# A change to a kernel

A Trainium2 kernel in raw Bass. Each change is traced through the code before it is run; then its result is given, and at the end why.

## The inputs

From the reference program:

~~~python
kernel_name = 'mk_adaln_d1_jaxref_r8_edb1f9'
~~~

The reference program's inputs, by name, type and shape:

~~~text
L0_attn_x: float32 [1, 2048, 256]
L0_attn_A_log: float32 [256, 16]
L0_attn_D_param: float32 [256]
L0_attn_x_proj_w: float32 [160, 256]
L0_attn_dt_proj_w: float32 [256, 128]
L0_attn_dt_proj_b: float32 [256]
L0_ffn_gate_w: float32 [704, 256]
L0_ffn_up_w: float32 [704, 256]
L0_ffn_down_w: float32 [256, 704]
L0_ffn_gate_s: float32 [704]
L0_ffn_up_s: float32 [704]
L0_ffn_down_s: float32 [256]
L0_c: float32 [1, 256]
L0_wmod: float32 [256, 1536]
~~~

## The kernel

This version passes the check below. Parts that the changes do not touch are left out, as marked.

~~~python
import concourse.bass as bass
import concourse.mybir as mybir
from contextlib import ExitStack
F32 = mybir.dt.float32
ALU = mybir.AluOpType
ACT = mybir.ActivationFunctionType
P = 128
T = 2048
D = 256
HALVES = D // P
N = 16
R = 128
INTER = 704
FULL = INTER // P
REST = INTER - FULL * P
EPS = 1e-5
EXP_CAP = 1e17
CHUNK = [256, 512, 512, 512, 256]
NCH = len(CHUNK)
TOK0 = [sum(CHUNK[:c]) for c in range(NCH)]
NBLK = [s // P for s in CHUNK]
BLK0 = [t // P for t in TOK0]
NPAIR = [b // 2 for b in NBLK]
PAIR0 = [b // 2 for b in BLK0]
COL_ALOG = 0
COL_D = COL_ALOG + HALVES * N
COL_DTB = COL_D + HALVES
COL_GS = COL_DTB + HALVES
COL_US = COL_GS + FULL + 1
COL_C = COL_US + FULL
NPACK = COL_C + HALVES
PLAN = {
    "vector": {
        0: ["L hdn3", "L hdn4", "K stats"], 1: ["K nmr"], 2: ["F stats"], 3: ["L out0", "F nmr"], 5: ["L out1"],
        8: ["F cap"], 9: ["F delta"], 12: ["F dterm", "K hdn5"], 13: ["K hdn0"], 14: ["K hdn1"], 15: ["K hdn2"],
    },
    "gpsimd": {0: ["K rstd"], 2: ["F rstd"]},
    "scalar": {
        2: ["K xn"], 3: ["K h2", "K gate0"], 4: ["K gate1", "F xn"], 5: ["F hmod"],
        6: ["F dt", "K gate2"], 7: ["F bT"], 8: ["F exp"], 9: ["F ln", "K gate3"],
# ... lines 41 to 47 left out
    },
    "sync": {0: ["B 1"], 3: ["L out0"], 4: ["B 2"], 5: ["L out1"], 7: ["F bT"], 8: ["B 3"], 12: ["B 4"]},
}
FIRST_F = -1
LAST = NCH + 1
def side_tasks(engine, step, slot):
    for task in PLAN[engine].get(slot, []):
        kind, name = task.split(" ")
        chunk = {"F": step + 1, "K": step - 1, "L": step - 2}.get(kind, step)
        if 0 <= chunk < NCH:
            if name in ("down2", "down3", "out1") and NBLK[chunk] < 4:
                continue
            yield kind, name, chunk
def bank_uses():
    order = ["mod"]
    for step in range(FIRST_F, LAST + 1):
        for slot in range(N):
            for kind, name, c in side_tasks("tensor", step, slot):
                key = f"{kind} {name}".replace("L", "K")
                if key in ("F xT", "F z", "K h2T"):
                    order += [(key, c, h) for h in range(HALVES)]
                elif key == "F dterm":
                    order += [(key, c, q) for q in range(NPAIR[c])]
                elif name[:4] == "down":
                    blk = int(name[-1])
                    if blk % 2 == 0:
                        order.append(("K down", c, blk // 2))
                else:
                    order.append((key, c, 0))
        if step == FIRST_F:
            order.append("gb row")
    return {use: i for i, use in enumerate(order)}
def adaln_block(nc, x, wmod, pack, down_s, xprojT, dtprojT, gateT, upT, downT, out):
    USE = bank_uses()
    SIDE = 3
    RING_HT = 3
    RING_DRIVE = 3
    RING_B = 2
    GROUP = 4
    MAXC = max(CHUNK)
    ctx = ExitStack()
    with ctx:
        def sb(name, shape):
            return ctx.enter_context(nc.sbuf_tensor(name, shape, F32))
        def bank(name):
            return ctx.enter_context(nc.psum_tensor(name, [P, 512], F32))
        def sem(name):
            return ctx.enter_context(nc.semaphore(name))
        pack_sb = sb("pack_sb", [P, NPACK])
        xproj_sb = sb("xproj_sb", [P, HALVES, R + 2 * N])
        dtproj_sb = sb("dtproj_sb", [P, D])
        gate_sb = sb("gate_sb", [P, HALVES, INTER])
        up_sb = sb("up_sb", [P, HALVES, INTER])
        mixed_sb = sb("mixed_sb", [P, HALVES, 2 * REST])
        down_sb = sb("down_sb", [P, FULL + 1, D])
        gbds = sb("gbds", [P, D])
        ident = sb("ident", [P, P])
        A = sb("A", [P, HALVES * N])
        sigc = sb("sigc", [P, HALVES])
        silc = sb("silc", [P, HALVES])
        silc_wide = sb("silc_wide", [P, HALVES, P])
        mod = sb("mod", [P, 12])
# ... lines 110 to 116 left out
        resid = sb("resid", [P, T // P, D])
        stats = {k: sb(f"stats_{k}", [P, 4, 6]) for k in "FK"}
        meanvar = {k: sb(f"meanvar_{k}", [P, 4, 2]) for k in "FK"}
        vareps = {k: sb(f"vareps_{k}", [P, 4]) for k in "FK"}
        rstd = {k: sb(f"rstd_{k}", [P, 4]) for k in "FK"}
        nmr = {k: sb(f"nmr_{k}", [P, 4]) for k in "FK"}
# ... lines 123 to 126 left out
        C_sb = sb("C_sb", [P, 2, 4, N])
        splus = sb("splus", [P, HALVES, MAXC])
        delta = sb("delta", [P, 2, HALVES, MAXC])
        u = sb("u", [P, 2, HALVES, MAXC])
        brow = [sb(f"brow{i}", [P, GROUP, MAXC]) for i in range(RING_B)]
        drive = [sb(f"drive{i}", [P, HALVES, MAXC]) for i in range(RING_DRIVE)]
        state = sb("state", [P, N, HALVES, MAXC])
        wmod_sb = state[:, N - 3:N, :, :].rearrange("p n h t -> p (n h t)").rearrange("p (k e) -> p k e", k=HALVES)
        h2 = sb("h2", [P, HALVES, MAXC])
        gates = sb("gates", [P, 2, FULL + 1, MAXC])
        up5 = sb("up5", [P, MAXC])
        bT_dram = nc.dram_tensor("bT_dram", (N, T), F32, kind="Internal").ap()
        decay = [bank(f"decay{i}") for i in range(2)]
        stateT = [bank(f"stateT{i}") for i in range(RING_HT)]
# ... lines 141 to 145 left out
        ffn_loaded = sem("ffn_loaded")
# ... lines 147 to 156 left out
        side_full = [sem(f"side_full{i}") for i in range(SIDE)]
        side_free = [sem(f"side_free{i}") for i in range(SIDE)]
        decay_ready = sem("decay_ready")
        drive_ready = sem("drive_ready")
        scan_done = sem("scan_done")
        stateT_ready = sem("stateT_ready")
        acc_done = sem("acc_done")
        brow_loaded = [sem(f"brow_loaded{i}") for i in range(RING_B)]
        bT_stored = sem("bT_stored")
# ... lines 166 to 177 left out
        out_stored = sem("out_stored")
        def upto_scan(c, n, h):
            return (c * N + n) * HALVES + h + 1
        def upto_drive(c, n):
            return c * N + n + 1
        def pair_no(c, n, q):
            return PAIR0[c] * N + n * NPAIR[c] + q
        def upto_acc(c, n, b):
            return BLK0[c] * N + n * NBLK[c] + b + 1
        def last_of_pair(number):
            return 2 * (number + 1)
        def side_bank(use):
            return side[USE[use] % SIDE], USE[use] % SIDE, USE[use] // SIDE
        def emptied(use):
            return side_free[USE[use] % SIDE], USE[use] // SIDE + 1
        block = ctx.enter_context(nc.Block())
        steps = range(FIRST_F, LAST + 1)
# ... lines 195 to 197 left out
        def _(sp):
            def load_x(c):
                b0, b1 = BLK0[c], BLK0[c] + NBLK[c]
                sp.dma_start(resid[:, b0:b1, :], x_dram[:, b0:b1, :]).then_inc(x_loaded[c], 16)
            def load_brow(group):
                c, g = divmod(group, N // GROUP)
                if g == 0:
                    sp.wait_ge(bT_stored, 16 * (c + 1))
                if group >= RING_B:
                    sp.wait_ge(drive_ready, GROUP * (group - RING_B + 1))
                rows = bT_dram[g * GROUP:(g + 1) * GROUP, TOK0[c]:TOK0[c] + CHUNK[c]]
                sp.dma_start(brow[group % RING_B][:, :, 0:CHUNK[c]], rows.partition_broadcast(P))\
                  .then_inc(brow_loaded[group % RING_B], 16)
# ... lines 211 to 215 left out
            for step in steps:
# ... lines 217 to 233 left out
                if step == FIRST_F:
                    load_brow(0)
            sp.wait_ge(out_stored, 16 * sum(NPAIR))
        @block.gpsimd
        def _(pool):
            nc.gpsimd.memset(ident[:, :], 0.0).then_inc(ident_ready, 1)
            nc.gpsimd.memset(minus_half[:, :], -0.5).then_inc(minus_half_ready, 1)
            pool.wait_ge(ident_ready, 1)
            nc.gpsimd.affine_select(out=ident[:, :], in_=ident[:, :], compare_op=ALU.not_equal, fill=1.0,
                                    base=0, pattern=[[-1, P]], channel_multiplier=1).then_inc(ident_ready, 1)
            pool.wait_ge(minus_half_ready, 1)
            def side_work(kind, name, c):
                nb = NBLK[c]
                if name == "rstd":
                    pool.wait_ge(meanvar_ready[kind], c + 1)
                    nc.gpsimd.tensor_scalar(vareps[kind][:, 0:nb], meanvar[kind][:, 0:nb, 1], EPS, 1.0,
                                            ALU.add, ALU.mult).then_inc(vareps_ready[kind], 1)
                    pool.wait_ge(vareps_ready[kind], c + 1)
                    nc.gpsimd.tensor_tensor(rstd[kind][:, 0:nb], vareps[kind][:, 0:nb], minus_half[:, 0:nb],
                                            ALU.pow).then_inc(rstd_ready[kind], 1)
            for step in steps:
                if step == 0:
                    pool.wait_ge(down_loaded, 48)
                    pool.wait_ge(mod_steps, 5)
                    nc.gpsimd.tensor_tensor(down_sb[:, 0:FULL, :], down_sb[:, 0:FULL, :],
                                            gbds[:, :].unsqueeze(1).to_broadcast([P, FULL, D]),
                                            ALU.mult).then_inc(down_scaled, 1)
                    pool.wait_ge(down_scaled, 1)
                    nc.gpsimd.tensor_tensor(down_sb[REST:P, FULL, :], down_sb[REST:P, FULL, :],
                                            gbds[REST:P, :], ALU.mult).then_inc(down_scaled, 1)
                    pool.wait_ge(down_scaled, 2)
                for n in range(N):
                    if 0 <= step < NCH:
                        c, S, j = step, CHUNK[step], step * N + n
                        if n == 0:
                            pool.wait_ge(u_ready, c + 1)
                        if n % GROUP == 0:
                            group = j // GROUP
                            pool.wait_ge(brow_loaded[group % RING_B], 16 * (group // RING_B + 1))
                        if j >= RING_DRIVE:
                            pool.wait_ge(scan_done, HALVES * (j - RING_DRIVE + 1))
                        b = brow[(j // GROUP) % RING_B][:, n % GROUP, 0:S]
                        nc.gpsimd.tensor_tensor(drive[j % RING_DRIVE][:, :, 0:S], u[:, c % 2, :, 0:S],
                                                b.unsqueeze(1).to_broadcast([P, HALVES, S]),
                                                ALU.mult).then_inc(drive_ready, 1)
                    for task in side_tasks("gpsimd", step, n):
                        side_work(*task)
        @block.scalar
        def _(act):
            act.dma_start(pack_sb[:, :], pack).then_inc(pack_loaded, 16)
            wmod_v = wmod.rearrange("(k p) e -> p k e", p=P)
            act.dma_start(wmod_sb[:, :, 0:3 * D], wmod_v[:, :, 0:3 * D]).then_inc(wmod_loaded, 16)
            act.dma_start(wmod_sb[:, :, 3 * D:], wmod_v[:, :, 3 * D:]).then_inc(wmod_loaded, 16)
            act.dma_start(gate_sb[:, :, :], gateT.rearrange("(k p) i -> p k i", p=P)).then_inc(ffn_loaded, 16)
            act.dma_start(up_sb[:, :, :], upT.rearrange("(k p) i -> p k i", p=P)).then_inc(ffn_loaded, 16)
            for w, at in ((gateT, 0), (upT, REST)):
                act.dma_start(mixed_sb[:, :, at:at + REST],
                              w.rearrange("(k p) i -> p k i", p=P)[:, :, FULL * P:]).then_inc(ffn_loaded, 16)
            act.dma_start(gbds[:, :], down_s.partition_broadcast(P)).then_inc(down_loaded, 16)
            act.dma_start(down_sb[:, 0:FULL, :],
                          downT[0:FULL * P, :].rearrange("(j p) d -> p j d", p=P)).then_inc(down_loaded, 16)
            act.dma_start(down_sb[REST:P, FULL, :], downT[FULL * P:, :]).then_inc(down_loaded, 16)
            nc.scalar.preload_act_table_set("natural_log_exp_and_others")
            act.wait_ge(pack_loaded, 16)
            nc.scalar.activation(sigc[:, :], pack_sb[:, COL_C:COL_C + HALVES], ACT.Exp, scale=-1.0)\
              .then_inc(expc_ready, 1)
            nc.scalar.activation(A[:, :], pack_sb[:, COL_ALOG:COL_ALOG + HALVES * N], ACT.Exp)\
              .then_inc(A_exp_ready, 1)
            def side_work(kind, name, c):
# ... lines 303 to 309 left out
                elif name in ("hmod", "h2"):
                    if name == "hmod":
                        to, key, at = hmod, "F xT", 0
                        act.wait_ge(mod_steps, 2)
                        if c:
                            act.wait_ge(u_ready, c)
                            act.wait_ge(*emptied(("F dterm", c - 1, NPAIR[c - 1] - 1)))
                    else:
                        to, key, at = h2, "K h2T", 6
                    for h in range(HALVES):
                        src, i, k = side_bank((key, c, h))
                        act.wait_ge(side_full[i], k + 1)
                        nc.scalar.activation(to[:, h, 0:S], src[:, 0:S], ACT.Identity,
                                             scale=mod[:, at + 2 + h:at + 3 + h],
                                             bias=mod[:, at + h:at + h + 1]).then_inc(side_free[i], 1)
                elif kind == "F" and name in ("dt", "bT", "c"):
                    src, i, k = side_bank((f"F {name}", c, 0))
                    if name == "bT" and c:
                        act.wait_ge(bT_stored, 16 * c)
                    act.wait_ge(side_full[i], k + 1)
                    if name == "dt":
                        to, src = dt_sb[:, 0:S], src[:, 0:S]
# ... lines 332 to 363 left out
                elif name == "silu":
                    for j in range(FULL):
                        act.wait_ge(*emptied((f"K gate{j}", c, 0)))
                    act.wait_ge(*emptied(("K mixed", c, 0)))
                    nc.scalar.activation(gates[:, c % 2, 0:FULL, 0:S], gates[:, c % 2, 0:FULL, 0:S], ACT.Silu)
                    nc.scalar.activation(gates[REST:P, c % 2, FULL, 0:S], gates[REST:P, c % 2, FULL, 0:S], ACT.Silu)\
                      .then_inc(silu_ready, 1)
                    nc.scalar.preload_act_table_set("natural_log_exp_and_others")
            for step in steps:
                if step == 0:
                    act.wait_ge(A_ready, 1)
                for n in range(N):
                    if 0 <= step < NCH:
                        c, S = step, CHUNK[step]
                        if n == 0:
                            act.wait_ge(*emptied(("F z", c, HALVES - 1)))
                        for h in range(HALVES):
                            i = upto_scan(c, n, h) - 1
                            if i >= 2:
                                act.wait_ge(scan_done, i - 1)
                            nc.scalar.activation(decay[i % 2][:, 0:S], delta[:, c % 2, h, 0:S], ACT.Exp,
                                                 scale=A[:, h * N + n:h * N + n + 1]).then_inc(decay_ready, 1)
                    for task in side_tasks("scalar", step, n):
                        side_work(*task)
        @block.vector
        def _(dve):
            dve.wait_ge(expc_ready, 1)
            nc.vector.tensor_scalar(sigc[:, :], sigc[:, :], 1.0, None, ALU.add).then_inc(silc_steps, 1)
            dve.wait_ge(silc_steps, 1)
            nc.vector.reciprocal(sigc[:, :], sigc[:, :]).then_inc(silc_steps, 1)
            dve.wait_ge(silc_steps, 2)
            nc.vector.tensor_tensor(silc[:, :], sigc[:, :], pack_sb[:, COL_C:COL_C + HALVES], ALU.mult)\
# ... lines 396 to 398 left out
              .then_inc(silc_steps, 1)
            dve.wait_ge(A_exp_ready, 1)
            nc.vector.tensor_scalar(A[:, :], A[:, :], -1.0, None, ALU.mult).then_inc(A_ready, 1)
            def ln_stats(kind, c):
                for b in range(NBLK[c]):
                    ins = nc.vector.bn_stats(stats[kind][:, b, :], resid[:, BLK0[c] + b, :])
                ins.then_inc(stats_ready[kind], 1)
                dve.wait_ge(stats_ready[kind], c + 1)
                for b in range(NBLK[c]):
                    ins = nc.vector.bn_aggr(meanvar[kind][:, b, :], stats[kind][:, b, :])
                ins.then_inc(meanvar_ready[kind], 1)
            def side_work(kind, name, c):
                S, nb = CHUNK[c], NBLK[c]
                if name == "stats":
                    if kind == "F":
                        dve.wait_ge(x_loaded[c], 16)
                    else:
                        dve.wait_ge(acc_done, upto_acc(c, N - 1, nb - 1))
                    ln_stats(kind, c)
                elif name == "nmr":
                    dve.wait_ge(rstd_ready[kind], c + 1)
                    nc.vector.scalar_tensor_tensor(nmr[kind][:, 0:nb], meanvar[kind][:, 0:nb, 0], -1.0,
                                                   rstd[kind][:, 0:nb], ALU.mult, ALU.mult)\
# ... lines 422 to 463 left out
                elif name[:3] == "out":
# ... lines 465 to 468 left out
                    nc.vector.tensor_tensor(resid[:, b:b + 2, :], resid[:, b:b + 2, :],
                                            src[:, :].rearrange("p (b d) -> p b d", b=2), ALU.add)\
                      .then_inc(side_free[i], 1)
            def add_state(c, n):
                for b in range(NBLK[c]):
                    number = pair_no(c, n, b // 2)
                    if b % 2 == 0:
                        dve.wait_ge(stateT_ready, number + 1)
                    if n:
                        dve.wait_ge(acc_done, upto_acc(c, n - 1, b))
                    elif b == 0:
                        dve.wait_ge(*emptied(("F c", c, 0)))
                        dve.wait_ge(*emptied(("F dterm", c, NPAIR[c] - 1)))
                    row = resid[:, BLK0[c] + b, :]
                    nc.vector.scalar_tensor_tensor(row, stateT[number % RING_HT][:, (b % 2) * D:(b % 2 + 1) * D],
                                                   C_sb[:, c % 2, b, n:n + 1], row, ALU.mult, ALU.add)\
                      .then_inc(acc_done, 1)
            clamp_count = [0]
            def clamp_gate(sign, to, gate, read=None):
                def link(ins):
                    clamp_count[0] += 1
                    ins.then_inc(clamp_steps, 1)
                    dve.wait_ge(clamp_steps, clamp_count[0])
# ... lines 492 to 500 left out
            def setup_mod():
                src, i, k = side_bank("mod")
                dve.wait_ge(side_full[i], k + 1)
                nc.vector.tensor_copy(mod[:, :], src[:, 0:12]).then_inc(side_free[i], 1)
                dve.wait_ge(side_free[i], k + 1)
                nc.vector.tensor_scalar(mod[:, 2:4], mod[:, 2:4], 1.0, None, ALU.add).then_inc(mod_steps, 1)
                nc.vector.tensor_scalar(mod[:, 8:10], mod[:, 8:10], 1.0, None, ALU.add).then_inc(mod_steps, 1)
                clamp_gate(sgn, ga, mod[:, 4:6])
                nc.vector.tensor_tensor(gaD[:, :], ga[:, :], pack_sb[:, COL_D:COL_D + HALVES], ALU.mult)\
                  .then_inc(mod_steps, 1)
                dve.wait_ge(mod_steps, 3)
                dve.wait_ge(ident_ready, 2)
                for h in range(HALVES):
                    ins = nc.vector.tensor_scalar(diag_gaD[:, h, :], ident[:, :], gaD[:, h:h + 1], None, ALU.mult)
                ins.then_inc(mod_steps, 1)
            def setup_gb():
                src, i, k = side_bank("gb row")
                dve.wait_ge(side_full[i], k + 1)
                clamp_gate(row_sgn, row_abs, src[:, 0:D], side_free[i])
                dve.wait_ge(down_loaded, 48)
                nc.vector.tensor_tensor(gbds[:, :], gbds[:, :], row_abs[:, :], ALU.mult).then_inc(mod_steps, 1)
            for step in steps:
                for n in range(N):
                    if 0 <= step < NCH:
                        c, S = step, CHUNK[step]
                        for h in range(HALVES):
                            i = upto_scan(c, n, h) - 1
                            dve.wait_ge(decay_ready, i + 1)
                            if h == 0:
                                dve.wait_ge(drive_ready, upto_drive(c, n))
                            before = state[:, n, h, CHUNK[c - 1] - 1:CHUNK[c - 1]] if c else 0.0
                            nc.vector.tensor_tensor_scan(state[:, n, h, 0:S], decay[i % 2][:, 0:S],
                                                         drive[(c * N + n) % RING_DRIVE][:, h, 0:S], before,
                                                         ALU.mult, ALU.add).then_inc(scan_done, 1)
                        if n:
                            add_state(c, n - 1)
                        elif c:
                            add_state(c - 1, N - 1)
                    elif step == NCH and n == 0:
                        add_state(NCH - 1, N - 1)
                    for task in side_tasks("vector", step, n):
                        side_work(*task)
                    if step == FIRST_F and n == 3:
                        setup_mod()
                if step == FIRST_F:
                    setup_gb()
        @block.tensor
        def _(pe):
            def take(use):
                to, i, k = side_bank(use)
                if k:
                    pe.wait_ge(side_free[i], k)
                return to, side_full[i]
            pe.wait_ge(wmod_loaded, 32)
            pe.wait_ge(silc_steps, 4)
            to, full = take("mod")
            for col in range(12):
                for k in range(HALVES):
                    ins = nc.tensor.matmul(to[:, col:col + 1], wmod_sb[:, k, col * P:(col + 1) * P],
                                           silc[:, k:k + 1], start=k == 0, stop=k == HALVES - 1)
            ins.then_inc(full, 1)
            pe.wait_ge(ident_ready, 2)
            def product(use, S, M, weights, data):
                to, full = take(use)
                for k in range(HALVES):
                    ins = nc.tensor.matmul(to[0:M, 0:S], weights(k), data(k), start=k == 0, stop=k == HALVES - 1)
                ins.then_inc(full, 1)
            def side_work(kind, name, c):
                S, nb = CHUNK[c], NBLK[c]
                if name in ("xT", "h2T"):
                    pe.wait_ge(xn_ready[kind], c + 1)
                    for h in range(HALVES):
                        to, full = take((f"{kind} {name}", c, h))
# ... lines 574 to 597 left out
                elif name == "dterm":
                    pe.wait_ge(mod_steps, 4)
                    for q in range(NPAIR[c]):
                        to, full = take(("F dterm", c, q))
                        for b in range(2):
                            for h in range(HALVES):
                                ins = nc.tensor.matmul(to[:, b * D + h * P:b * D + (h + 1) * P],
                                                       hmod[:, h, (2 * q + b) * P:(2 * q + b + 1) * P],
                                                       diag_gaD[:, h, :], start=True, stop=True)
                        ins.then_inc(full, 1)
                elif name[:4] == "gate" or name[:2] == "up":
                    w, j = (gate_sb, int(name[4:])) if name[0] == "g" else (up_sb, int(name[2:]))
                    pe.wait_ge(ffn_loaded, 64)
                    pe.wait_ge(*emptied(("K h2T", c, HALVES - 1)))
                    product((f"K {name}", c, 0), S, P, lambda k: w[:, k, j * P:(j + 1) * P],
                            lambda k: h2[:, k, 0:S])
                elif name == "mixed":
                    product(("K mixed", c, 0), S, P, lambda k: mixed_sb[:, k, :], lambda k: h2[:, k, 0:S])
                elif name[:4] == "down":
                    b = int(name[4:])
                    if b == 0:
                        pe.wait_ge(down_scaled, 2)
                        pe.wait_ge(*emptied((f"K up{FULL - 1}", c, 0)))
                        pe.wait_ge(hdn5_ready, c + 1)
                    to, i, k = side_bank(("K down", c, b // 2))
                    if b % 2 == 0 and k:
# ... lines 624 to 629 left out
                                           start=False, stop=True)
                    if b % 2:
                        ins.then_inc(side_full[i], 1)
            for step in steps:
                for n in range(N):
                    if 0 <= step < NCH:
                        c = step
                        pe.wait_ge(scan_done, upto_scan(c, n, HALVES - 1))
                        for q in range(NPAIR[c]):
                            number = pair_no(c, n, q)
                            if number >= RING_HT:
                                pe.wait_ge(acc_done, last_of_pair(number - RING_HT))
                            to = stateT[number % RING_HT]
                            for b in range(2):
                                for h in range(HALVES):
                                    ins = nc.tensor.transpose(
                                        to[:, b * D + h * P:b * D + (h + 1) * P],
                                        state[:, n, h, (2 * q + b) * P:(2 * q + b + 1) * P], ident[:, :])
                            ins.then_inc(stateT_ready, 1)
                    for task in side_tasks("tensor", step, n):
                        side_work(*task)
                if step == FIRST_F:
                    to, full = take("gb row")
                    for k in range(HALVES):
                        ins = nc.tensor.matmul(to[:, 0:D], silc_wide[:, k, :], wmod_sb[:, k, 5 * D:6 * D],
                                               start=k == 0, stop=k == HALVES - 1)
                    ins.then_inc(full, 1)
def kernel(L0_attn_x, L0_attn_A_log, L0_attn_D_param, L0_attn_x_proj_w, L0_attn_dt_proj_w, L0_attn_dt_proj_b,
           L0_ffn_gate_w, L0_ffn_up_w, L0_ffn_down_w, L0_ffn_gate_s, L0_ffn_up_s, L0_ffn_down_s, L0_c, L0_wmod):
    import numpy as np
    import concourse.bacc as bacc
    from concourse.bass_utils import run_bass_kernel_spmd
    def cols(v):
        return np.asarray(v).reshape(-1, P).T
    gate_s, up_s = np.asarray(L0_ffn_gate_s), np.asarray(L0_ffn_up_s)
    whole = FULL * P
    pack = np.concatenate([
        np.asarray(L0_attn_A_log).reshape(HALVES, P, N).transpose(1, 0, 2).reshape(P, HALVES * N),
        cols(L0_attn_D_param), cols(L0_attn_dt_proj_b),
        cols(gate_s[:whole]), np.concatenate([gate_s[whole:], up_s[whole:]])[:, None], cols(up_s[:whole]),
        cols(np.asarray(L0_c)[0]),
    ], axis=1)
    arrays = {
        "x": np.asarray(L0_attn_x)[0],
        "wmod": np.asarray(L0_wmod),
        "pack": pack,
        "down_s": np.asarray(L0_ffn_down_s),
        "xprojT": np.asarray(L0_attn_x_proj_w).T,
        "dtprojT": np.asarray(L0_attn_dt_proj_w).T,
        "gateT": np.asarray(L0_ffn_gate_w).T,
        "upT": np.asarray(L0_ffn_up_w).T,
        "downT": np.asarray(L0_ffn_down_w).T,
    }
    arrays = {k: np.ascontiguousarray(v) for k, v in arrays.items()}
    nc = bacc.Bacc("TRN2", target_bir_lowering=False, num_devices=1)
    args = [nc.dram_tensor(f"in_{k}", v.shape, mybir.dt.from_np(v.dtype), kind="ExternalInput").ap()
            for k, v in arrays.items()]
    out = nc.dram_tensor("out_0", (T, D), F32, kind="ExternalOutput").ap()
    adaln_block(nc, *args, out)
    r = run_bass_kernel_spmd(nc, [{f"in_{k}": v for k, v in arrays.items()}], core_ids=[0])
    return r.results[0]["out_0"].reshape(1, T, D)
~~~

## The check

Each version is built for the chip and then run in the instruction-level simulator with its race detector on. The run must end, and the outputs must be finite and agree with the reference within bounds. A version can fail by a data race, a semaphore race, a deadlock, NaN or inf, wrong values, a read of memory that it has not written, or a refusal by the build. The simulator fills memory that was never written with NaN and refuses most reads of bytes that still belong to an earlier tile. The race detector takes semaphore waits and drains, with what follows from them, as order. Queue order serves between TensorE's matmuls and transposes, except in the row-tile case below; on another engine it does not order a compute instruction's write after an earlier compute instruction's read, whatever the distance. It also counts as data races, when nothing orders them, two engines on one PSUM bank and 32-partition quadrant, reads included; two matmuls from different row tiles of one tiling mode into one bank and quadrant; and two Pool instructions in which different Q7 cores both read or both write the same 16 partitions, the cores being counted from each operand's start partition. A wait on an engine's compute instruction covers its earlier compute instructions. Most reads of SBUF or PSUM bytes last written under another tensor's name are refused, padding included.

## Change 1, to the kernel above

~~~diff
--- before.py
+++ after.py
@@ -2,6 +2,8 @@
 import concourse.mybir as mybir
 from contextlib import ExitStack
 F32 = mybir.dt.float32
+F32R = mybir.dt.float32r
+I32 = mybir.dt.int32
 ALU = mybir.AluOpType
 ACT = mybir.ActivationFunctionType
 P = 128
@@ -31,10 +33,10 @@
 NPACK = COL_C + HALVES
 PLAN = {
     "vector": {
-        0: ["L hdn3", "L hdn4", "K stats"], 1: ["K nmr"], 2: ["F stats"], 3: ["L out0", "F nmr"], 5: ["L out1"],
+        0: ["L hdn3", "L hdn4", "K acc2", "K stats"], 1: ["K nmr"], 2: ["F stats"], 3: ["L out0", "F nmr"], 5: ["L out1"],
         8: ["F cap"], 9: ["F delta"], 12: ["F dterm", "K hdn5"], 13: ["K hdn0"], 14: ["K hdn1"], 15: ["K hdn2"],
     },
-    "gpsimd": {0: ["K rstd"], 2: ["F rstd"]},
+    "gpsimd": {0: ["K rstd"], 2: ["F rstd"], 3: ["K lo"]},
     "scalar": {
         2: ["K xn"], 3: ["K h2", "K gate0"], 4: ["K gate1", "F xn"], 5: ["F hmod"],
         6: ["F dt", "K gate2"], 7: ["F bT"], 8: ["F exp"], 9: ["F ln", "K gate3"],
@@ -48,6 +50,10 @@
     },
     "sync": {0: ["B 1"], 3: ["L out0"], 4: ["B 2"], 5: ["L out1"], 7: ["F bT"], 8: ["B 3"], 12: ["B 4"]},
 }
+ACT_STATES = [0, 4, 8, 12]
+KEEP_LAG = 3
+MUL_LAG = 1
+SUM_LAG = 3
 FIRST_F = -1
 LAST = NCH + 1
 def side_tasks(engine, step, slot):
@@ -58,6 +64,9 @@
             if name in ("down2", "down3", "out1") and NBLK[chunk] < 4:
                 continue
             yield kind, name, chunk
+def lagged(step, slot, lag):
+    j = step * N + slot - lag
+    return [divmod(j, N)] if 0 <= j < NCH * N else []
 def bank_uses():
     order = ["mod"]
     for step in range(FIRST_F, LAST + 1):
@@ -76,29 +85,34 @@
                     order.append((key, c, 0))
         if step == FIRST_F:
             order.append("gb row")
+        if step == 0:
+            order.append("same")
     return {use: i for i, use in enumerate(order)}
 def adaln_block(nc, x, wmod, pack, down_s, xprojT, dtprojT, gateT, upT, downT, out):
     USE = bank_uses()
     SIDE = 3
     RING_HT = 3
-    RING_DRIVE = 3
+    RING_STATE = 5
     RING_B = 2
     GROUP = 4
     MAXC = max(CHUNK)
     ctx = ExitStack()
     with ctx:
-        def sb(name, shape):
-            return ctx.enter_context(nc.sbuf_tensor(name, shape, F32))
+        def sb(name, shape, dtype=F32):
+            return ctx.enter_context(nc.sbuf_tensor(name, shape, dtype))
         def bank(name):
             return ctx.enter_context(nc.psum_tensor(name, [P, 512], F32))
         def sem(name):
             return ctx.enter_context(nc.semaphore(name))
+        wmod_sb = sb("wmod_sb", [P, HALVES, 6 * D])
         pack_sb = sb("pack_sb", [P, NPACK])
         xproj_sb = sb("xproj_sb", [P, HALVES, R + 2 * N])
         dtproj_sb = sb("dtproj_sb", [P, D])
-        gate_sb = sb("gate_sb", [P, HALVES, INTER])
-        up_sb = sb("up_sb", [P, HALVES, INTER])
-        mixed_sb = sb("mixed_sb", [P, HALVES, 2 * REST])
+        ffn_sb = sb("ffn_sb", [P, HALVES, 2 * INTER])
+        ffn_hi = sb("ffn_hi", [P, HALVES, 2 * INTER], F32R)
+        same = sb("same", [P, 1])
+        ones = sb("ones", [P, 1])
+        needs_full = sb("needs_full", [1, 1], I32)
         down_sb = sb("down_sb", [P, FULL + 1, D])
         gbds = sb("gbds", [P, D])
         ident = sb("ident", [P, P])
@@ -129,10 +143,13 @@
         delta = sb("delta", [P, 2, HALVES, MAXC])
         u = sb("u", [P, 2, HALVES, MAXC])
         brow = [sb(f"brow{i}", [P, GROUP, MAXC]) for i in range(RING_B)]
-        drive = [sb(f"drive{i}", [P, HALVES, MAXC]) for i in range(RING_DRIVE)]
-        state = sb("state", [P, N, HALVES, MAXC])
-        wmod_sb = state[:, N - 3:N, :, :].rearrange("p n h t -> p (n h t)").rearrange("p (k e) -> p k e", k=HALVES)
+        state = [sb(f"state{i}", [P, HALVES, MAXC]) for i in range(RING_STATE)]
+        last = sb("last", [P, N, HALVES])
+        acc2 = sb("acc2", [P, 4, D])
+        prod = [sb(f"prod{i}", [P, 4, D]) for i in range(2)]
         h2 = sb("h2", [P, HALVES, MAXC])
+        h2_hi = sb("h2_hi", [P, HALVES, MAXC], F32R)
+        h2_lo = sb("h2_lo", [P, HALVES, MAXC], F32R)
         gates = sb("gates", [P, 2, FULL + 1, MAXC])
         up5 = sb("up5", [P, MAXC])
         bT_dram = nc.dram_tensor("bT_dram", (N, T), F32, kind="Internal").ap()
@@ -159,6 +176,14 @@
         decay_ready = sem("decay_ready")
         drive_ready = sem("drive_ready")
         scan_done = sem("scan_done")
+        last_kept = sem("last_kept")
+        prod_ready = sem("prod_ready")
+        acc2_ready = sem("acc2_ready")
+        acc2_added = sem("acc2_added")
+        h2_lo_ready = sem("h2_lo_ready")
+        ffn_hi_ready = sem("ffn_hi_ready")
+        same_steps = sem("same_steps")
+        ones_ready = sem("ones_ready")
         stateT_ready = sem("stateT_ready")
         acc_done = sem("acc_done")
         brow_loaded = [sem(f"brow_loaded{i}") for i in range(RING_B)]
@@ -182,10 +207,19 @@
             return c * N + n + 1
         def pair_no(c, n, q):
             return PAIR0[c] * N + n * NPAIR[c] + q
+        def dve_states(n):
+            return n + 1 - sum(m <= n for m in ACT_STATES)
         def upto_acc(c, n, b):
-            return BLK0[c] * N + n * NBLK[c] + b + 1
-        def last_of_pair(number):
-            return 2 * (number + 1)
+            return BLK0[c] * dve_states(N - 1) + (dve_states(n) - 1) * NBLK[c] + b + 1
+        def upto_prod(c, n, q=-1):
+            return PAIR0[c] * len(ACT_STATES) + ACT_STATES.index(n) * NPAIR[c] + q % NPAIR[c] + 1
+        def upto_acc2(c, n):
+            return c * (len(ACT_STATES) - 1) + ACT_STATES.index(n)
+        def pair_read(c, n, q):
+            if n in ACT_STATES:
+                return prod_ready, upto_prod(c, n, q)
+            return acc_done, upto_acc(c, n, 2 * q + 1)
+        PAIRS = [(c, n, q) for c in range(NCH) for n in range(N) for q in range(NPAIR[c])]
         def side_bank(use):
             return side[USE[use] % SIDE], USE[use] % SIDE, USE[use] // SIDE
         def emptied(use):
@@ -242,15 +276,32 @@
             nc.gpsimd.affine_select(out=ident[:, :], in_=ident[:, :], compare_op=ALU.not_equal, fill=1.0,
                                     base=0, pattern=[[-1, P]], channel_multiplier=1).then_inc(ident_ready, 1)
             pool.wait_ge(minus_half_ready, 1)
+            nc.gpsimd.memset(ones[:, :], 1.0).then_inc(ones_ready, 1)
             def side_work(kind, name, c):
-                nb = NBLK[c]
-                if name == "rstd":
+                nb, S = NBLK[c], CHUNK[c]
+                if name == "lo":
+                    pool.wait_ge(*emptied(("K h2T", c, HALVES - 1)))
+                    nc.gpsimd.tensor_tensor(h2_lo[:, :, 0:S], h2[:, :, 0:S], h2_hi[:, :, 0:S].bitcast(F32),
+                                            ALU.subtract).then_inc(h2_lo_ready, 1)
+                elif name == "rstd":
                     pool.wait_ge(meanvar_ready[kind], c + 1)
                     nc.gpsimd.tensor_scalar(vareps[kind][:, 0:nb], meanvar[kind][:, 0:nb, 1], EPS, 1.0,
                                             ALU.add, ALU.mult).then_inc(vareps_ready[kind], 1)
                     pool.wait_ge(vareps_ready[kind], c + 1)
                     nc.gpsimd.tensor_tensor(rstd[kind][:, 0:nb], vareps[kind][:, 0:nb], minus_half[:, 0:nb],
                                             ALU.pow).then_inc(rstd_ready[kind], 1)
+            def keep_last(c, n):
+                pool.wait_ge(scan_done, upto_scan(c, n, HALVES - 1))
+                nc.gpsimd.tensor_copy(last[:, n, :], state[(c * N + n) % RING_STATE][:, :, CHUNK[c] - 1])\
+                  .then_inc(last_kept, 1)
+            def add_product(c, n):
+                m, nb = ACT_STATES.index(n), NBLK[c]
+                if m:
+                    pool.wait_ge(prod_ready, upto_prod(c, n))
+                    if m > 1:
+                        pool.wait_ge(acc2_ready, upto_acc2(c, ACT_STATES[m - 1]))
+                    nc.gpsimd.tensor_tensor(acc2[:, 0:nb, :], acc2[:, 0:nb, :], prod[m % 2][:, 0:nb, :],
+                                            ALU.add).then_inc(acc2_ready, 1)
             for step in steps:
                 if step == 0:
                     pool.wait_ge(down_loaded, 48)
@@ -270,12 +321,19 @@
                         if n % GROUP == 0:
                             group = j // GROUP
                             pool.wait_ge(brow_loaded[group % RING_B], 16 * (group // RING_B + 1))
-                        if j >= RING_DRIVE:
-                            pool.wait_ge(scan_done, HALVES * (j - RING_DRIVE + 1))
+                        if j >= RING_STATE:
+                            cb, nb_ = divmod(j - RING_STATE, N)
+                            pool.wait_ge(stateT_ready, pair_no(cb, nb_, NPAIR[cb] - 1) + 1)
                         b = brow[(j // GROUP) % RING_B][:, n % GROUP, 0:S]
-                        nc.gpsimd.tensor_tensor(drive[j % RING_DRIVE][:, :, 0:S], u[:, c % 2, :, 0:S],
+                        nc.gpsimd.tensor_tensor(state[j % RING_STATE][:, :, 0:S], u[:, c % 2, :, 0:S],
                                                 b.unsqueeze(1).to_broadcast([P, HALVES, S]),
                                                 ALU.mult).then_inc(drive_ready, 1)
+                    for c, m in lagged(step, n, KEEP_LAG):
+                        if c < NCH - 1:
+                            keep_last(c, m)
+                    for c, m in lagged(step, n, SUM_LAG):
+                        if m in ACT_STATES:
+                            add_product(c, m)
                     for task in side_tasks("gpsimd", step, n):
                         side_work(*task)
         @block.scalar
@@ -284,11 +342,11 @@
             wmod_v = wmod.rearrange("(k p) e -> p k e", p=P)
             act.dma_start(wmod_sb[:, :, 0:3 * D], wmod_v[:, :, 0:3 * D]).then_inc(wmod_loaded, 16)
             act.dma_start(wmod_sb[:, :, 3 * D:], wmod_v[:, :, 3 * D:]).then_inc(wmod_loaded, 16)
-            act.dma_start(gate_sb[:, :, :], gateT.rearrange("(k p) i -> p k i", p=P)).then_inc(ffn_loaded, 16)
-            act.dma_start(up_sb[:, :, :], upT.rearrange("(k p) i -> p k i", p=P)).then_inc(ffn_loaded, 16)
-            for w, at in ((gateT, 0), (upT, REST)):
-                act.dma_start(mixed_sb[:, :, at:at + REST],
-                              w.rearrange("(k p) i -> p k i", p=P)[:, :, FULL * P:]).then_inc(ffn_loaded, 16)
+            for m, w in enumerate((gateT, upT)):
+                w = w.rearrange("(k p) i -> p k i", p=P)
+                whole, rest = m * FULL * P, 2 * FULL * P + m * REST
+                act.dma_start(ffn_sb[:, :, whole:whole + FULL * P], w[:, :, 0:FULL * P]).then_inc(ffn_loaded, 16)
+                act.dma_start(ffn_sb[:, :, rest:rest + REST], w[:, :, FULL * P:]).then_inc(ffn_loaded, 16)
             act.dma_start(gbds[:, :], down_s.partition_broadcast(P)).then_inc(down_loaded, 16)
             act.dma_start(down_sb[:, 0:FULL, :],
                           downT[0:FULL * P, :].rearrange("(j p) d -> p j d", p=P)).then_inc(down_loaded, 16)
@@ -319,6 +377,10 @@
                     for h in range(HALVES):
                         src, i, k = side_bank((key, c, h))
                         act.wait_ge(side_full[i], k + 1)
+                        if name == "h2":
+                            nc.scalar.activation(h2_hi[:, h, 0:S], src[:, 0:S], ACT.Identity,
+                                                 scale=mod[:, at + 2 + h:at + 3 + h],
+                                                 bias=mod[:, at + h:at + h + 1])
                         nc.scalar.activation(to[:, h, 0:S], src[:, 0:S], ACT.Identity,
                                              scale=mod[:, at + 2 + h:at + 3 + h],
                                              bias=mod[:, at + h:at + h + 1]).then_inc(side_free[i], 1)
@@ -369,6 +431,24 @@
                     nc.scalar.activation(gates[REST:P, c % 2, FULL, 0:S], gates[REST:P, c % 2, FULL, 0:S], ACT.Silu)\
                       .then_inc(silu_ready, 1)
                     nc.scalar.preload_act_table_set("natural_log_exp_and_others")
+            def multiply(c, n):
+                m = ACT_STATES.index(n)
+                if m == 0:
+                    act.wait_ge(*emptied(("F c", c, 0)))
+                    if c:
+                        act.wait_ge(acc2_added, c)
+                elif m > 2:
+                    act.wait_ge(acc2_ready, upto_acc2(c, ACT_STATES[m - 2]))
+                elif c:
+                    act.wait_ge(acc2_ready, upto_acc2(c - 1, ACT_STATES[-1]))
+                for q in range(NPAIR[c]):
+                    number = pair_no(c, n, q)
+                    act.wait_ge(stateT_ready, number + 1)
+                    for b in range(2):
+                        ins = nc.scalar.activation((prod[m % 2] if m else acc2)[:, 2 * q + b, :],
+                                                   stateT[number % RING_HT][:, b * D:(b + 1) * D], ACT.Copy,
+                                                   scale=C_sb[:, c % 2, 2 * q + b, n:n + 1])
+                    ins.then_inc(prod_ready, 1)
             for step in steps:
                 if step == 0:
                     act.wait_ge(A_ready, 1)
@@ -383,6 +463,9 @@
                                 act.wait_ge(scan_done, i - 1)
                             nc.scalar.activation(decay[i % 2][:, 0:S], delta[:, c % 2, h, 0:S], ACT.Exp,
                                                  scale=A[:, h * N + n:h * N + n + 1]).then_inc(decay_ready, 1)
+                    for c, m in lagged(step, n, MUL_LAG):
+                        if m in ACT_STATES:
+                            multiply(c, m)
                     for task in side_tasks("scalar", step, n):
                         side_work(*task)
         @block.vector
@@ -399,6 +482,8 @@
               .then_inc(silc_steps, 1)
             dve.wait_ge(A_exp_ready, 1)
             nc.vector.tensor_scalar(A[:, :], A[:, :], -1.0, None, ALU.mult).then_inc(A_ready, 1)
+            gates_flat = gates[:, :, :, :].rearrange("p a j t -> p (a j t)")[:, 0:2 * HALVES * INTER]\
+                .rearrange("p (k i) -> p k i", k=HALVES)
             def ln_stats(kind, c):
                 for b in range(NBLK[c]):
                     ins = nc.vector.bn_stats(stats[kind][:, b, :], resid[:, BLK0[c] + b, :])
@@ -413,8 +498,14 @@
                     if kind == "F":
                         dve.wait_ge(x_loaded[c], 16)
                     else:
-                        dve.wait_ge(acc_done, upto_acc(c, N - 1, nb - 1))
+                        dve.wait_ge(acc2_added, c + 1)
                     ln_stats(kind, c)
+                elif name == "acc2":
+                    m = ACT_STATES[-1]
+                    dve.wait_ge(acc2_ready, upto_acc2(c, m))
+                    dve.wait_ge(acc_done, upto_acc(c, N - 1, nb - 1))
+                    to = resid[:, BLK0[c]:BLK0[c] + nb, :]
+                    nc.vector.tensor_tensor(to, to, acc2[:, 0:nb, :], ALU.add).then_inc(acc2_added, 1)
                 elif name == "nmr":
                     dve.wait_ge(rstd_ready[kind], c + 1)
                     nc.vector.scalar_tensor_tensor(nmr[kind][:, 0:nb], meanvar[kind][:, 0:nb, 0], -1.0,
@@ -474,8 +565,8 @@
                     number = pair_no(c, n, b // 2)
                     if b % 2 == 0:
                         dve.wait_ge(stateT_ready, number + 1)
-                    if n:
-                        dve.wait_ge(acc_done, upto_acc(c, n - 1, b))
+                    if dve_states(n) > 1:
+                        dve.wait_ge(acc_done, upto_acc(c, n, b) - NBLK[c])
                     elif b == 0:
                         dve.wait_ge(*emptied(("F c", c, 0)))
                         dve.wait_ge(*emptied(("F dterm", c, NPAIR[c] - 1)))
@@ -528,22 +619,38 @@
                             dve.wait_ge(decay_ready, i + 1)
                             if h == 0:
                                 dve.wait_ge(drive_ready, upto_drive(c, n))
-                            before = state[:, n, h, CHUNK[c - 1] - 1:CHUNK[c - 1]] if c else 0.0
-                            nc.vector.tensor_tensor_scan(state[:, n, h, 0:S], decay[i % 2][:, 0:S],
-                                                         drive[(c * N + n) % RING_DRIVE][:, h, 0:S], before,
+                            if c and h == 0:
+                                dve.wait_ge(last_kept, (c - 1) * N + n + 1)
+                            before = last[:, n, h:h + 1] if c else 0.0
+                            to = state[(c * N + n) % RING_STATE][:, h, 0:S]
+                            nc.vector.tensor_tensor_scan(to, decay[i % 2][:, 0:S], to, before,
                                                          ALU.mult, ALU.add).then_inc(scan_done, 1)
-                        if n:
+                        if n and n - 1 not in ACT_STATES:
                             add_state(c, n - 1)
-                        elif c:
+                        elif n == 0 and c:
                             add_state(c - 1, N - 1)
                     elif step == NCH and n == 0:
                         add_state(NCH - 1, N - 1)
                     for task in side_tasks("vector", step, n):
                         side_work(*task)
+                    if step == 0 and n == 4:
+                        dve.wait_ge(ffn_loaded, 64)
+                        nc.vector.tensor_copy(ffn_hi[:, :, :], ffn_sb[:, :, :]).then_inc(same_steps, 1)
+                        dve.wait_ge(same_steps, 1)
+                        nc.vector.tensor_tensor(gates_flat, ffn_hi[:, :, :].bitcast(F32), ffn_sb[:, :, :],
+                                                ALU.is_equal).then_inc(same_steps, 1)
+                        dve.wait_ge(same_steps, 2)
+                        nc.vector.tensor_reduce(same[:, :], gates_flat, mybir.AxisListType.XY, ALU.min)\
+                          .then_inc(same_steps, 1)
                     if step == FIRST_F and n == 3:
                         setup_mod()
                 if step == FIRST_F:
                     setup_gb()
+                if step == 0:
+                    src, i, k = side_bank("same")
+                    dve.wait_ge(side_full[i], k + 1)
+                    nc.vector.tensor_scalar(needs_full[:, :], src[0:1, 0:1], P - 0.5, None, ALU.is_lt)\
+                      .then_inc(side_free[i], 1)
         @block.tensor
         def _(pe):
             def take(use):
@@ -565,7 +672,7 @@
                 for k in range(HALVES):
                     ins = nc.tensor.matmul(to[0:M, 0:S], weights(k), data(k), start=k == 0, stop=k == HALVES - 1)
                 ins.then_inc(full, 1)
-            def side_work(kind, name, c):
+            def side_work(kind, name, c, full_weights):
                 S, nb = CHUNK[c], NBLK[c]
                 if name in ("xT", "h2T"):
                     pe.wait_ge(xn_ready[kind], c + 1)
@@ -605,14 +712,21 @@
                                                        hmod[:, h, (2 * q + b) * P:(2 * q + b + 1) * P],
                                                        diag_gaD[:, h, :], start=True, stop=True)
                         ins.then_inc(full, 1)
-                elif name[:4] == "gate" or name[:2] == "up":
-                    w, j = (gate_sb, int(name[4:])) if name[0] == "g" else (up_sb, int(name[2:]))
-                    pe.wait_ge(ffn_loaded, 64)
+                elif name == "mixed" or name[:4] == "gate" or name[:2] == "up":
+                    j = 2 * FULL if name == "mixed" else int(name[4:]) if name[0] == "g" else FULL + int(name[2:])
+                    tile = slice(j * P, (j + 1) * P)
                     pe.wait_ge(*emptied(("K h2T", c, HALVES - 1)))
-                    product((f"K {name}", c, 0), S, P, lambda k: w[:, k, j * P:(j + 1) * P],
-                            lambda k: h2[:, k, 0:S])
-                elif name == "mixed":
-                    product(("K mixed", c, 0), S, P, lambda k: mixed_sb[:, k, :], lambda k: h2[:, k, 0:S])
+                    if full_weights:
+                        product((f"K {name}", c, 0), S, P, lambda k: ffn_sb[:, k, tile], lambda k: h2[:, k, 0:S])
+                    else:
+                        pe.wait_ge(h2_lo_ready, c + 1)
+                        to, full = take((f"K {name}", c, 0))
+                        for part in (h2_hi, h2_lo):
+                            for k in range(HALVES):
+                                ins = nc.tensor.matmul(to[:, 0:S], ffn_hi[:, k, tile], part[:, k, 0:S],
+                                                       start=part is h2_hi and k == 0,
+                                                       stop=part is h2_lo and k == HALVES - 1)
+                        ins.then_inc(full, 1)
                 elif name[:4] == "down":
                     b = int(name[4:])
                     if b == 0:
@@ -630,7 +744,7 @@
                                            start=False, stop=True)
                     if b % 2:
                         ins.then_inc(side_full[i], 1)
-            for step in steps:
+            def run_step(step, full_weights):
                 for n in range(N):
                     if 0 <= step < NCH:
                         c = step
@@ -638,22 +752,35 @@
                         for q in range(NPAIR[c]):
                             number = pair_no(c, n, q)
                             if number >= RING_HT:
-                                pe.wait_ge(acc_done, last_of_pair(number - RING_HT))
+                                pe.wait_ge(*pair_read(*PAIRS[number - RING_HT]))
                             to = stateT[number % RING_HT]
                             for b in range(2):
                                 for h in range(HALVES):
                                     ins = nc.tensor.transpose(
                                         to[:, b * D + h * P:b * D + (h + 1) * P],
-                                        state[:, n, h, (2 * q + b) * P:(2 * q + b + 1) * P], ident[:, :])
+                                        state[(c * N + n) % RING_STATE][:, h, (2 * q + b) * P:(2 * q + b + 1) * P], ident[:, :])
                             ins.then_inc(stateT_ready, 1)
                     for task in side_tasks("tensor", step, n):
-                        side_work(*task)
-                if step == FIRST_F:
-                    to, full = take("gb row")
-                    for k in range(HALVES):
-                        ins = nc.tensor.matmul(to[:, 0:D], silc_wide[:, k, :], wmod_sb[:, k, 5 * D:6 * D],
-                                               start=k == 0, stop=k == HALVES - 1)
-                    ins.then_inc(full, 1)
+                        side_work(*task, full_weights)
+            run_step(FIRST_F, True)
+            to, full = take("gb row")
+            for k in range(HALVES):
+                ins = nc.tensor.matmul(to[:, 0:D], silc_wide[:, k, :], wmod_sb[:, k, 5 * D:6 * D],
+                                       start=k == 0, stop=k == HALVES - 1)
+            ins.then_inc(full, 1)
+            run_step(0, True)
+            pe.wait_ge(ones_ready, 1)
+            pe.wait_ge(same_steps, 3)
+            to, full = take("same")
+            nc.tensor.matmul(to[0:1, 0:1], same[:, :], ones[:, :], start=True, stop=True).then_inc(full, 1)
+            pe.wait_ge(*emptied("same"))
+            flag = pe.value_load(needs_full[0:1, 0:1], min_val=0, max_val=1)
+            with pe.If(flag == 0):
+                for step in range(1, LAST + 1):
+                    run_step(step, False)
+            with pe.Else():
+                for step in range(1, LAST + 1):
+                    run_step(step, True)
 def kernel(L0_attn_x, L0_attn_A_log, L0_attn_D_param, L0_attn_x_proj_w, L0_attn_dt_proj_w, L0_attn_dt_proj_b,
            L0_ffn_gate_w, L0_ffn_up_w, L0_ffn_down_w, L0_ffn_gate_s, L0_ffn_up_s, L0_ffn_down_s, L0_c, L0_wmod):
     import numpy as np
~~~

### Trace

1. Hunks in order.
- Constants: F32R, I32; PLAN gains vector "K acc2" (slot 0) and gpsimd "K lo" (slot 3); ACT_STATES, KEEP_LAG=3, MUL_LAG=1, SUM_LAG=3, `lagged`.
- `bank_uses`: use "same" after step 0.
- Buffers: own `wmod_sb`; `ffn_sb`, `ffn_hi`, `same`, `ones`, `needs_full`; `state` becomes a ring of 5 shared with drive; `last`, `acc2`, `prod[2]`, `h2_hi`, `h2_lo`.
- Semaphores: last_kept, prod_ready, acc2_ready, acc2_added, h2_lo_ready, ffn_hi_ready, same_steps, ones_ready.
- Counts: `upto_acc`, `upto_prod`, `upto_acc2`, `pair_read`.
- Pool: ones memset, "lo", `keep_last`, `add_product`, drive written into `state[j % 5]`.
- ACT: ffn loads, `h2_hi`, `multiply` for states 0, 4, 8, 12.
- DVE: "acc2", scan in place, `last` as carry, the same test, needs_full.
- PE: `run_step`, two-part product, matmul for "same", value_load, If/Else.

2. Space. Removed bytes per partition: gate and up 5632 each, mixed 1024, state 65536, drive 12288, in all 90112. Added: wmod 12288, ffn_sb 11264, ffn_hi 11264, state ring 20480, last 128, acc2 4096, prod 8192, h2_hi and h2_lo 8192, plus a few words, about 75.9 KB. The total shrinks.

3. Bank "same". It is numbered after every step 0 use. PE takes it after `run_step(0, True)`, and DVE reads it after its own step 0. Does PE's step 0 need DVE's step 1? PE slot 15 of chunk 0 (NPAIR 1) has number 15 and waits for pair 12, which is n=12, an ACT state read at ACT slot 13. No cycle. `pe.wait_ge(*emptied("same"))` orders the value_load after needs_full is written.

4. `stateT` ring in a four-block chunk, NPAIR 2. For (n, q=0) the wait is on (n-2, q=1), and for (n, q=1) on (n-1, q=0). If n-1 is an ACT state, `multiply` runs at ACT slot n, after decays of slot n, which need scans only up to i-1. If n-1 is a DVE state, `add_state(c, n - 1)` follows the scan of n. Neither needs PE's slot n to have finished its second pair. No cycle.

5. Accumulation counts. `dve_states(15)` is 12, so chunk 0 (2 blocks) gives 24 increments. For n=1, dve_states is 1, so acc values are 1 and 2. n=2: `upto_acc(c, n, b) - NBLK[c]` is again 1, 2. n=5: dve_states is 4, values 7 and 8, waiting 5 and 6, which are those of n=3. Right. For n=1, b=0 the `elif b == 0` waits on F c and F dterm remain.

6. `prod` and `acc2`. ACT writes acc2 for m=0 after `acc2_added, c`. Pool m=1 waits prod_ready of n=4, which covers the m=0 write. m=2 and m=3 wait the previous acc2_ready. ACT m=3 overwrites prod[1] after `acc2_ready` for m=1. m=1 and m=2 in the next chunk wait `upto_acc2(c - 1, 12)`, that is 3c. DVE adds after acc2_ready 3(c+1). All accesses are ordered.

7. The same test. `gates_flat` takes 2816 of 6144 elements; DVE writes it, then reduces it with same_steps waits 1 and 2. ACT's first gates write is at step 1, behind a PE product issued after `pe.wait_ge(same_steps, 3)`. Ordered. That wait also covers ffn_hi.

8. `h2_hi`, `h2_lo`. Pool reads `h2` and `h2_hi` after `emptied(("K h2T", c, 1))`; PE waits `h2_lo_ready, c + 1` in the False branch. The next chunk's ACT write follows side_full of h2T, a PE increment later than those products. Ordered in that branch. In the True branch PE does not wait for lo, so Pool's reads of h2 have a weaker chain; whether it runs depends on the weights. Left aside.

9. The state ring: writers and readers of `state[0]`, chunk 0. Pool drive j=0 writes, DVE scan rewrites after drive_ready 1, and PE transposes after scan_done 2, giving stateT_ready 1. Pool also reads it: `keep_last(0, 0)` at slot 3 (KEEP_LAG 3), `nc.gpsimd.tensor_copy(last[:, n, :], state[(c * N + n) % RING_STATE][:, :, CHUNK[c] - 1])`, column 255 of both halves, incrementing last_kept to 1. The next writer is Pool's drive j=5 at slot 5, columns 0:256 of both halves, so column 255 is overwritten.

10. What orders the write of slot 5 after the read of slot 3? Both are on Pool. Queue order on Pool does not order a write after an earlier read under the stated check. The Trainium skill's GPSIMD Engine Reference says that completion gates only what waits on the instruction's semaphore, and does not hold back the next Pool instruction. So a wait by Pool on something that follows `keep_last(0, 0)`, or an explicit drain, is required.

11. Waits of Pool between the two. Slot 4: `brow_loaded` for group 1, whose load has no drive_ready wait (group 1 is below RING_B). Drive j=4 has no ring wait. `keep_last(0, 1)` waits scan_done 4, behind drive_ready 2, incremented at slot 1, before the read. Slot 4 has no Pool task. Slot 5: `pool.wait_ge(stateT_ready, pair_no(cb, nb_, NPAIR[cb] - 1) + 1)` is stateT_ready 1, descending from drive j=0 and scan j=0 only. None follows the copy.

12. Does last_kept help? Its only waiter is DVE, `dve.wait_ge(last_kept, (c - 1) * N + n + 1)`, first in step 1. Step 0's chain cannot pass through it. "F rstd" self-waits on vareps_ready at slot 2, before the copy. The finding stands: read and overwrite of `state[0]` column 255 are unordered, on every schedule.

13. A middle trip, j=20 (chunk 1, n=4): the copy is at j=23 and the overwrite by drive j=25, waiting on stateT_ready for j=20. DVE's last_kept wait for scan 20 asks for 5, long past. "K lo" at slot 3 precedes neither with a wait on the copy. The gap recurs. For the last chunk keep_last is skipped, so no new read there.

14. `last` itself: Pool writes last[:, n] after scan_done of the same state, which covers DVE's read of the old value; DVE reads after last_kept. Ordered.

15. Weighing. Counts, banks and rings of stateT, prod and acc2 close. The certain fault is Pool's copy of the last column followed by Pool's drive into the same ring buffer, first at j=0 and j=5, with no wait on last_kept by Pool. It is met in step 0, ahead of the branch whose course depends on the data. The forecast is a data race.

Verdict before the run: it fails with a data race (chance of passing: 9 in 100).

### Result

The version failed with a data race.

~~~text
RaceCondition: Single-core race (core 0)
WRITE(state0) without proper synchronization with prior op READ(state0) which is Pool instruction #20, but this WRITE is only synchronized with Pool instructions through #17.
Prior Instruction I-160 :  PL TensorCopy wait:S[scan_done]>=2 out=[dt.float32@last_set:[[32, 128], [1, 2]]] in=[dt.float32@state0_set+255:[[1024, 128], [512, 2]]]  update:S[last_kept]++1
Current Instruction I-166 :  PL TensorTensor wait:S[stateT_ready]>=1 out=[dt.float32@state0_set:[[1024, 128], [512, 2], [1, 256]]] in=[dt.float32@u_set:[[2048, 128], [512, 2], [1, 256]], dt.float32@brow1_set+512:[[2048, 128], [0, 2], [1, 256]]] op=AluOpType.mult  update:S[drive_ready]++1
~~~

## Trying a fix

Steps 9 to 12 found this. Pool instruction #20 is `keep_last(0, 0)`, reading `state0` from +255; I-166 is drive j=5, whose only ring wait is `stateT_ready` 1. Pool must also wait for `last_kept` to reach j - RING_STATE + 1, capped at (NCH - 1) * N, since the final chunk is not kept.

~~~diff
--- before.py
+++ after.py
@@ -325,4 +325,5 @@
                             cb, nb_ = divmod(j - RING_STATE, N)
                             pool.wait_ge(stateT_ready, pair_no(cb, nb_, NPAIR[cb] - 1) + 1)
+                            pool.wait_ge(last_kept, min(j - RING_STATE + 1, (NCH - 1) * N))
                         b = brow[(j // GROUP) % RING_B][:, n % GROUP, 0:S]
                         nc.gpsimd.tensor_tensor(state[j % RING_STATE][:, :, 0:S], u[:, c % 2, :, 0:S],
~~~

Drive j now waits for the copy of state j - 5. With KEEP_LAG 3 the copies up to j - 4 already stand before it in Pool's queue, and they need scans no later than j - 4, so the wait can be met. The cap equals the 64 copies made in all. The remaining risk is a second fault hidden behind the first, in the later steps or the branch; the printed waits on `acc2`, `prod` and `h2_lo` appear closed, so a pass is likely. Chance of passing: 81 in 100.

The patched version passed the check.

The pass confirms that the wait orders the pair and ends; it does not show the untaken weights branch clean, and the patched version was not run on a chip. The patch cures the race that the check reports: a drive now starts only after every Q7 core has finished the copy five states back. By the skill pages cited below, each core already did its own share in that order, so on a chip the wait is not expected to change a value. The cap of 64 adds no order, since j=68 already waits for 64. A wait directly after each `keep_last` would also serve, but sooner than needed.

## Why change 1 failed

The rule that decides is the check's: outside TensorE, queue order does not order a compute instruction's write after an earlier compute instruction's read, whatever the distance. Before the change Pool only wrote `drive`, DVE read it, and `scan_done` guarded the refill; DVE took the carry from `state`, which Pool did not touch.

On a chip only the checker objects: both operands start at partition 0 and span 128, so each Q7 core reads and later writes its own 16 partitions. The Trainium skill's GPSIMD Engine Reference has a core start the next instruction once its share of the previous one is finished, and its TensorE page calls GPSIMD strict FIFO per Q7 core. No chip run was made.

The trace in hindsight. Steps 9 to 12 decided it and hold. Recounted: space removed 90112 bytes and added about 75.9 KB, 24 accumulations in chunk 0, `acc2_ready` 3c, 2816 of 6144 gate elements, `last_kept` 5 at j=20.

Step 10 used the skill page only for what a semaphore gates and did not weigh that each core finishes its own share first, which bears on the chip. Step 8 left the full-weights branch open. It closes by code: Pool's later drives in the same step follow "K lo" and feed scans that ACT's decays wait for before the next chunk's `h2` write.

To carry over. When a ring buffer gains a second reader on the engine that also refills it, both being compute instructions, and that engine is not TensorE, check that the refill has a wait that follows that read, on the reader's own semaphore, on that of a later compute instruction of the engine or through a chain over other engines, or that an explicit drain stands between the two. A wait on another engine's read that does not itself follow it, or the engine's queue order, does not satisfy this checker.
